# A change to a kernel

A Trainium2 kernel in Tile. Each change is traced through the code before it is run; then its result is given, and at the end why.

## The reference

~~~python
import numpy as np
import jax
import jax.numpy as jnp
def _softmax(x, axis=-1):
    return jax.nn.softmax(x, axis=axis)
def _gelu(x):
    return jax.nn.gelu(x, approximate=True)
def _silu(x):
    return jax.nn.silu(x)
def _sigmoid(x):
    return jax.nn.sigmoid(x)
def _layernorm(x, axis=-1, eps=1e-05):
    m = jnp.mean(x, axis=axis, keepdims=True)
    v = jnp.var(x, axis=axis, keepdims=True)
    return (x - m) / jnp.sqrt(v + eps)
def _scatter_add(tgt, idx, src, axis=0):
    return tgt.at[idx].add(src)
def _segment_sum(src, seg, n):
    return jax.ops.segment_sum(src, seg, n)
kernel_name = 'mk_sandwich_d1_jaxref_r4_050e3d'
def setup_inputs(seed: int=0):
    np.random.seed(seed)
    _w = jnp.asarray
    def _L0_attn_setup():
        import jax, jax.numpy as jnp
        import numpy as np
        H = 1024
        D = H // 4
        key = jax.random.key(seed)
        k1, k2, k3, k4, k5 = jax.random.split(key, 5)
        x = jax.random.normal(k1, (4, 1024, H), dtype=jnp.float32)
        s_in = 1.0 / np.sqrt(H)
        Wqkv = jax.random.normal(k2, (H, 3 * D), dtype=jnp.float32) * s_in
        bqkv = jax.random.normal(k3, (3 * D,), dtype=jnp.float32) * 0.01
        Wo = jax.random.normal(k4, (D, H), dtype=jnp.float32) * (1.0 / np.sqrt(D))
        bo = jax.random.normal(k5, (H,), dtype=jnp.float32) * 0.01
        return {'x': x, 'Wqkv': Wqkv, 'bqkv': bqkv, 'Wo': Wo, 'bo': bo}
    _L0_attn_in = _L0_attn_setup()
    def _L0_ffn_setup():
        import jax, jax.numpy as jnp
        import numpy as np
        D = 1024
        F = 2752
        B, S = (4, 512)
        key = jax.random.key(seed)
        k_x, k_g, k_u, k_d = jax.random.split(key, 4)
        scale = 0.02
        return {'x': jax.random.normal(k_x, (B, S, D), dtype=jnp.float32), 'W_gate': jax.random.normal(k_g, (F, D), dtype=jnp.float32) * scale, 'W_up': jax.random.normal(k_u, (F, D), dtype=jnp.float32) * scale, 'W_down': jax.random.normal(k_d, (D, F), dtype=jnp.float32) * scale}
    _L0_ffn_in = _L0_ffn_setup()
    _d = {'L0_attn_x': _L0_attn_in['x'], 'L0_attn_Wqkv': _L0_attn_in['Wqkv'], 'L0_attn_bqkv': _L0_attn_in['bqkv'], 'L0_attn_Wo': _L0_attn_in['Wo'], 'L0_attn_bo': _L0_attn_in['bo'], 'L0_ffn_W_gate': _L0_ffn_in['W_gate'], 'L0_ffn_W_up': _L0_ffn_in['W_up'], 'L0_ffn_W_down': _L0_ffn_in['W_down']}
    _x0 = _d['L0_attn_x']
    _d['L0_attn_x'] = jax.random.normal(jax.random.fold_in(jax.random.key(seed), 1), (1, 2048, 1024), dtype=_x0.dtype)
    del _x0
    return _d
def reference(L0_attn_x, L0_attn_Wqkv, L0_attn_bqkv, L0_attn_Wo, L0_attn_bo, L0_ffn_W_gate, L0_ffn_W_up, L0_ffn_W_down):
    def _L0_attn_ref(x, Wqkv, bqkv, Wo, bo):
        import jax, jax.numpy as jnp
        import numpy as np
        H = 1024
        D = H // 4
        B, S, C = x.shape
        d = C // 4
        qkv = jnp.einsum('bsc,cf->bsf', x, Wqkv) + bqkv
        qkv = qkv.reshape(B, S, 3, d)
        q, k, v = (qkv[:, :, 0], qkv[:, :, 1], qkv[:, :, 2])
        scale = 1.0 / jnp.sqrt(jnp.float32(d)).astype(x.dtype)
        attn = jnp.einsum('bqd,bkd->bqk', q, k) * scale
        attn = jax.nn.softmax(attn, axis=-1)
        out = jnp.einsum('bqk,bkd->bqd', attn, v)
        return jnp.einsum('bqd,dc->bqc', out, Wo) + bo
    def _L0_ffn_ref(x, W_gate, W_up, W_down):
        import jax, jax.numpy as jnp
        import numpy as np
        D = 1024
        F = 2752
        B, S = (4, 512)
        out_shape = x.shape[:-1] + (W_down.shape[0],)
        xt = x.reshape(-1, x.shape[-1])
        up = xt @ W_up.T
        gate = jax.nn.silu(xt @ W_gate.T)
        y = gate * up @ W_down.T
        return y.reshape(out_shape)
    x = L0_attn_x
    x = x + _layernorm(_L0_attn_ref(_layernorm(x, axis=-1), L0_attn_Wqkv, L0_attn_bqkv, L0_attn_Wo, L0_attn_bo), axis=-1)
    x = x + _layernorm(_L0_ffn_ref(_layernorm(x, axis=-1), L0_ffn_W_gate, L0_ffn_W_up, L0_ffn_W_down), axis=-1)
    return x
_drawn_inputs = setup_inputs
def setup_inputs(seed=0):
    import zlib
    import numpy as np
    out = dict(_drawn_inputs(seed))
    spreads = {}
    factors = {}
    for name, (base, spread) in spreads.items():
        noise = np.random.default_rng([zlib.crc32(name.encode()), seed]).standard_normal(out[name].shape)
        drawn = base * np.exp(spread * noise) if base else spread * noise
        out[name] = jnp.asarray(drawn.astype(out[name].dtype))
    for name, factor in factors.items():
        out[name] = (out[name] * factor).astype(out[name].dtype)
    return out
~~~

## The kernel

This version passes the check below.

~~~python
from contextlib import ExitStack
import concourse.bass as bass
import concourse.tile as tile
from concourse import mybir
from concourse.masks import make_identity
from concourse._compat import with_exitstack
F32 = mybir.dt.float32
F32R = mybir.dt.float32r
AF = mybir.ActivationFunctionType
ALU = mybir.AluOpType
AX = mybir.AxisListType
PSUM = bass.MemoryType.PSUM
P = 128
T = 2048
C = 1024
D = 256
F = 2752
NT = T // P
NC_ = C // P
G = 512
NG = T // G
TB = G // P
FB = F // P
FR = F - FB * P
NKB = T // P
EPS = 1e-5
@with_exitstack
def block_kernel(ctx, tc, x, wqk, wv, bqk, bv, wo, bo, wgu, wlast, wd, out):
    nc = tc.nc
    def pool(name, side=None, **kw):
        return tc.alloc_tile_pool(name=name, bufs=1, side=side, reuse_waits="tile", **kw)
    def tl(p, shape, dt, name):
        return p.tile(shape, dt, tag=name, name=name, bufs=1)
    cpool = pool("const")
    ident = tl(cpool, [P, P], F32, "ident")
    make_identity(nc, ident)
    bqk_s = tl(cpool, [P, 4], F32, "bqk_s")
    bv_s = tl(cpool, [P, D], F32, "bv_s")
    bo_s = tl(cpool, [P, C], F32, "bo_s")
    mhalf = tl(cpool, [P, 1], F32, "mhalf")
    nc.vector.memset(mhalf, -0.5)
    NSM = 12
    small = [tl(cpool, [P, 32], F32, f"small{i}") for i in range(NSM)]
    small_n = [0]
    def small_tile():
        small_n[0] += 1
        return small[small_n[0] % NSM]
    bank_pool = pool("banks", space=PSUM)
    bank = [tl(bank_pool, [P, 512], F32, f"bank{i}") for i in range(8)]
    dram = ctx.enter_context(tc.tile_pool(name="dram", bufs=1, space=bass.MemoryType.DRAM))
    q_d = [tl(dram, [P, 2, G], F32, f"q_d{g}") for g in range(NG)]
    x1_d = [tl(dram, [P, C], F32, f"x1_d{t}") for t in range(NT)]
    def f32(ap):
        return ap.bitcast(F32)
    def split(hi, lo, src):
        nc.scalar.copy(hi, src)
        nc.vector.tensor_tensor(lo, src, f32(hi), ALU.subtract)
    def norm_stats(halves):
        s = small_tile()
        for i, h in enumerate(halves):
            nc.vector.bn_stats(s[:, 6 * i : 6 * i + 6], h)
        nc.vector.bn_aggr(s[:, 12:14], s[:, 0:12])
        nc.gpsimd.tensor_scalar(s[:, 14:15], s[:, 13:14], EPS, None, ALU.add)
        nc.gpsimd.tensor_tensor(s[:, 15:16], s[:, 14:15], mhalf, ALU.pow)
        return s[:, 12:13], s[:, 15:16], s
    def norm_rows(t):
        m, r, _ = norm_stats([t[:, 0:512], t[:, 512:1024]])
        nc.vector.tensor_scalar(t, t, m, r, ALU.subtract, ALU.mult)
    def transpose_rows(t, dst, tb, banks):
        for hf in range(2):
            b = banks[hf]
            for j in range(4):
                cb = 4 * hf + j
                nc.tensor.transpose(b[:, j * P : (j + 1) * P], t[:, cb * P : (cb + 1) * P], ident)
            src = b.rearrange("p (j t) -> p j t", j=4)
            cols = slice(tb * P, (tb + 1) * P)
            split(dst[:, 4 * hf : 4 * hf + 4, 0, cols], dst[:, 4 * hf : 4 * hf + 4, 1, cols], src)
    def mm3(o, w, m, first, last):
        nc.tensor.matmul(o, w[0], m[0], start=first, stop=False)
        nc.tensor.matmul(o, w[0], m[1], start=False, stop=False)
        nc.tensor.matmul(o, w[1], m[0], start=False, stop=last)
    kpool = pool("k")
    kT = [[tl(kpool, [P, 2, G], F32R, f"k{d}_{g}") for g in range(NG)] for d in range(2)]
    vpool = pool("v")
    vt = [tl(vpool, [P, 2, D], F32R, f"v{k}") for k in range(NKB)]
    f1 = pool("f1")
    xin = [tl(f1, [P, C], F32, f"xin{i}") for i in range(3)]
    wraw = [tl(f1, [P, 8, P], F32, f"wraw{i}") for i in range(2)]
    qst = [tl(f1, [P, G], F32, f"qst{i}") for i in range(2)]
    r1 = pool("r1")
    xT = [tl(r1, [P, 8, 2, G], F32R, f"xT{i}") for i in range(2)]
    wqk_s = [tl(r1, [P, 8, 2, P], F32R, f"wqk{i}") for i in range(4)]
    wv_s = tl(r1, [P, 8, 2, D], F32R, "wv_s")
    def load_x(t):
        nc.sync.dma_start(xin[t % 3], x[t * P : (t + 1) * P, :])
    nc.scalar.dma_start(bqk_s, bqk)
    for t in range(3):
        load_x(t)
    raw_n = [0]
    def load_wqk(i):
        r = wraw[raw_n[0] % 2]
        raw_n[0] += 1
        nc.scalar.dma_start(r, wqk[i])
        split(wqk_s[i][:, :, 0, :], wqk_s[i][:, :, 1, :], r)
    def load_wv(i):
        r = wraw[raw_n[0] % 2]
        raw_n[0] += 1
        rr = r.rearrange("p a b -> p (a b)").rearrange("p (d f) -> p d f", f=D)
        nc.scalar.dma_start(rr, wv[:, 4 * i : 4 * i + 4, :])
        split(wv_s[:, 4 * i : 4 * i + 4, 0, :], wv_s[:, 4 * i : 4 * i + 4, 1, :], rr)
    def prep1(t, banks):
        norm_rows(xin[t % 3])
        transpose_rows(xin[t % 3], xT[(t // TB) % 2], t % TB, banks)
        if t + 3 < NT:
            load_x(t + 3)
    def qk(g, i, b):
        xg = xT[g % 2]
        for c in range(8):
            mm3(b, (wqk_s[i][:, c, 0, :], wqk_s[i][:, c, 1, :]), (xg[:, c, 0, :], xg[:, c, 1, :]), c == 0, c == 7)
        if i < 2:
            dst = kT[i][g]
            nc.scalar.activation(dst[:, 0, :], b, AF.Identity, bias=bqk_s[:, i : i + 1])
            nc.vector.scalar_tensor_tensor(dst[:, 1, :], b, bqk_s[:, i : i + 1], f32(dst[:, 0, :]), ALU.add, ALU.subtract)
        else:
            s = qst[i % 2]
            nc.scalar.activation(s, b, AF.Identity, bias=bqk_s[:, i : i + 1])
            nc.sync.dma_start(q_d[g][:, i - 2, :], s)
    def v_block(g, tb, b):
        xg = xT[g % 2]
        cols = slice(tb * P, (tb + 1) * P)
        for c in range(8):
            nc.tensor.matmul(b, xg[:, c, 0, cols], wv_s[:, c, :, :].rearrange("p a f -> p (a f)"), start=(c == 0), stop=False)
            nc.tensor.matmul(b[:, D:], xg[:, c, 1, cols], wv_s[:, c, 0, :], start=False, stop=(c == 7))
        dst = vt[g * TB + tb]
        s = vst[tb % 2]
        nc.vector.tensor_tensor(s, b[:, :D], bv_s, ALU.add)
        nc.vector.tensor_tensor(s, b[:, D:], s, ALU.add)
        split(dst[:, 0, :], dst[:, 1, :], s)
    vst = [tl(cpool, [P, D], F32, f"vst{i}") for i in range(2)]
    qs = [tl(cpool, [P, 2, 2, P], F32R, f"qs{i}") for i in range(2)]
    qraw = [tl(cpool, [P, 2, P], F32, f"qraw{i}") for i in range(2)]
    for tb in range(TB):
        prep1(tb, (bank[2 * (tb % 2)], bank[2 * (tb % 2) + 1]))
        if tb < 4:
            load_wqk(tb)
    load_wv(0)
    load_wv(1)
    nc.scalar.dma_start(bv_s, bv.partition_broadcast(P))
    nc.scalar.dma_start(bo_s, bo.partition_broadcast(P))
    def q_load(i):
        nc.sync.dma_start(qraw[i % 2], q_d[i // TB][:, :, (i % TB) * P : (i % TB + 1) * P])
        q = qs[i % 2]
        nc.gpsimd.tensor_copy(q[:, 0, :, :], qraw[i % 2])
        nc.gpsimd.tensor_tensor(q[:, 1, :, :], qraw[i % 2], f32(q[:, 0, :, :]), ALU.subtract)
    def scores(i):
        q = qs[i % 2]
        for kc in range(4):
            for d in range(2):
                k = kT[d][kc]
                mm3(bank[kc], (q[:, 0, d, :], q[:, 1, d, :]), (k[:, 0, :], k[:, 1, :]), d == 0, d == 1)
    for g in range(NG):
        for i in range(4):
            qk(g, i, bank[4 + i % 2])
            if g + 1 < NG:
                prep1((g + 1) * TB + i, (bank[2 * (i % 2)], bank[2 * (i % 2) + 1]))
        if g == NG - 1:
            q_load(0)
            q_load(1)
            scores(0)
        for tb in range(TB):
            v_block(g, tb, bank[6 + tb % 2])
    r1.release()
    f1.release()
    wpool = pool("wffn", side="right")
    NW = 3
    wt = [tl(wpool, [P, 8, 2, P], F32R, f"wt{i}") for i in range(NW)]
    wdt = [tl(wpool, [P, 2, 512], F32R, f"wdt{i}") for i in range(3)]
    wr = [tl(wpool, [P, 8, P], F32, f"wr{i}") for i in range(2)]
    wdr = [tl(wpool, [P, 512], F32, f"wdr{i}") for i in range(2)]
    w_n, wd_n = [0], [0]
    def load_w(src):
        i = w_n[0]
        w_n[0] += 1
        r, w = wr[i % 2], wt[i % NW]
        nc.sync.dma_start(r, src)
        split(w[:, :, 0, :], w[:, :, 1, :], r)
        return w
    def load_wd(fb, half):
        i = wd_n[0]
        wd_n[0] += 1
        r, w = wdr[i % 2], wdt[i % 3]
        n = P if fb < FB else FR
        nc.sync.dma_start(r[:n, :], wd[fb * P : fb * P + n, half * 512 : half * 512 + 512])
        if fb < FB:
            split(w[:, 0, :], w[:, 1, :], r)
        else:
            split(w[0:FR, 0, :], w[FR : 2 * FR, 0, :], r[:FR, :])
        return w
    r2 = pool("r2")
    pt = [tl(r2, [P, 2, 4, P], F32R, f"pt{i}") for i in range(8)]
    oT = [tl(r2, [P, 2, 2, P], F32R, f"oT{i}") for i in range(2)]
    wo_s = [tl(r2, [P, 2, C], F32R, f"wo{i}") for i in range(2)]
    f2 = pool("f2")
    pe_ = [tl(f2, [P, T], F32, f"p{i}") for i in range(2)]
    xr = [tl(f2, [P, C], F32, f"xr{i}") for i in range(2)]
    at = tl(f2, [P, C], F32, "at")
    o_s = [tl(f2, [P, D], F32, f"o{i}") for i in range(2)]
    for d in range(2):
        nc.scalar.dma_start(xr[d], wo[d * P : (d + 1) * P, :])
        split(wo_s[d][:, 0, :], wo_s[d][:, 1, :], xr[d])
    sums = {}
    def softmax(i):
        s = small_tile()
        for kc in range(4):
            nc.vector.tensor_reduce(s[:, kc : kc + 1], bank[kc], AX.X, ALU.max)
        nc.vector.tensor_reduce(s[:, 4:5], s[:, 0:4], AX.X, ALU.max)
        nc.vector.tensor_scalar(s[:, 5:6], s[:, 4:5], -1.0 / 16.0, None, ALU.mult)
        for kc in range(4):
            nc.scalar.activation(
                pe_[i % 2][:, kc * 512 : (kc + 1) * 512], bank[kc], AF.Exp,
                bias=s[:, 5:6], scale=1.0 / 16.0, accum_out=s[:, 8 + kc : 9 + kc],
            )
        nc.vector.tensor_reduce(s[:, 12:13], s[:, 8:12], AX.X, ALU.add)
        nc.vector.reciprocal(s[:, 13:14], s[:, 12:13])
        sums[i] = s[:, 13:14]
    def transp_p(i):
        for j in range(4):
            b = bank[4 + j % 2]
            for k in range(4):
                kb = 4 * j + k
                nc.tensor.transpose(b[:, k * P : (k + 1) * P], pe_[i % 2][:, kb * P : (kb + 1) * P], ident)
            t = pt[(4 * i + j) % 8]
            split(t[:, 0, :, :], t[:, 1, :, :], b.rearrange("p (k q) -> p k q", k=4))
    def attend(i):
        b = bank[6]
        for kb in range(NKB):
            t = pt[(4 * i + kb // 4) % 8]
            nc.tensor.matmul(b, t[:, 0, kb % 4, :], vt[kb].rearrange("p a f -> p (a f)"), start=(kb == 0), stop=False)
            nc.tensor.matmul(b[:, D:], t[:, 1, kb % 4, :], vt[kb][:, 0, :], start=False, stop=(kb == NKB - 1))
        o = o_s[i % 2]
        nc.scalar.activation(o, b[:, D:], AF.Copy, scale=sums[i])
        nc.vector.scalar_tensor_tensor(o, b[:, :D], sums[i], o, ALU.mult, ALU.add)
    def transp_o(i):
        b = bank[7]
        for d in range(2):
            nc.tensor.transpose(b[:, d * P : (d + 1) * P], o_s[i % 2][:, d * P : (d + 1) * P], ident)
        t = oT[i % 2]
        split(t[:, 0, :, :], t[:, 1, :, :], b[:, :D].rearrange("p (d q) -> p d q", d=2))
    def proj_o(i):
        xt = xr[i % 2]
        nc.sync.dma_start(xt, x[i * P : (i + 1) * P, :])
        t = oT[i % 2]
        for h in range(2):
            b = bank[6 + h]
            cols = slice(h * 512, h * 512 + 512)
            for d in range(2):
                mm3(b, (t[:, 0, d, :], t[:, 1, d, :]), (wo_s[d][:, 0, cols], wo_s[d][:, 1, cols]), d == 0, d == 1)
            nc.vector.tensor_tensor(at[:, cols], b, bo_s[:, cols], ALU.add)
        m, r, s = norm_stats([at[:, 0:512], at[:, 512:1024]])
        nc.gpsimd.tensor_scalar(s[:, 16:17], m, r, -1.0, ALU.mult, ALU.mult)
        nc.scalar.activation(at, at, AF.Identity, bias=s[:, 16:17], scale=r)
        nc.gpsimd.tensor_tensor(xt, xt, at, ALU.add)
        nc.sync.dma_start(x1_d[i], xt)
    softmax(0)
    for i in range(1, NT):
        scores(i)
        softmax(i)
        if i + 1 < NT:
            q_load(i + 1)
        if i >= 2:
            transp_o(i - 2)
        transp_p(i - 1)
        if i >= 2:
            proj_o(i - 2)
        attend(i - 1)
    gu = {}
    gu[0] = (load_w(wgu[0, 0]), load_w(wgu[0, 1]))
    transp_o(NT - 2)
    transp_p(NT - 1)
    proj_o(NT - 2)
    attend(NT - 1)
    transp_o(NT - 1)
    proj_o(NT - 1)
    f2.release()
    r2.release()
    vpool.release()
    kpool.release()
    r3 = pool("r3")
    xT3 = tl(r3, [P, 8, 2, G], F32R, "xT3")
    f3 = pool("f3")
    xi = [tl(f3, [P, C], F32, f"xi{i}") for i in range(2)]
    xo = [tl(f3, [P, C], F32, f"xo{i}") for i in range(2)]
    y0 = [tl(f3, [P, 512], F32, f"y0_{i}") for i in range(4)]
    hs = [tl(f3, [P, G], F32, f"hs{i}") for i in range(3)]
    r4 = pool("r4")
    ht = [tl(r4, [P, 2, G], F32R, f"h{i}") for i in range(FB + 1)]
    nc.vector.memset(f32(ht[FB]), 0.0)
    def prep3(t, banks):
        xt = xi[t % 2]
        nc.sync.dma_start(xt, x1_d[t])
        norm_rows(xt)
        transpose_rows(xt, xT3, t % TB, banks)
    def gemm_gu(w, b):
        for c in range(8):
            mm3(b, (w[:, c, 0, :], w[:, c, 1, :]), (xT3[:, c, 0, :], xT3[:, c, 1, :]), c == 0, c == 7)
    h_n = [0]
    def gate_up(fb, mm, step):
        s = hs[h_n[0] % 3]
        h_n[0] += 1
        h = ht[fb]
        if fb < FB:
            bg, bu = mm[(2 * step) % 4], mm[(2 * step + 1) % 4]
            gemm_gu(gu[fb][0], bg)
            gemm_gu(gu[fb][1], bu)
            nc.scalar.activation(s, bg, AF.Silu)
            nc.vector.tensor_tensor(s, bu, s, ALU.mult)
            split(h[:, 0, :], h[:, 1, :], s)
        else:
            b = mm[(2 * step) % 4]
            gemm_gu(gu[fb][0], b)
            nc.scalar.activation(s[:FR, :], b[:FR, :], AF.Silu)
            nc.vector.tensor_tensor(s[:FR, :], b[FR : 2 * FR, :], s[:FR, :], ALU.mult)
            nc.scalar.copy(h[:FR, 0, :], s[:FR, :])
            nc.vector.tensor_copy(h[FR : 2 * FR, 0, :], s[:FR, :])
            nc.vector.tensor_tensor(h[:FR, 1, :], s[:FR, :], f32(h[:FR, 0, :]), ALU.subtract)
    def down(fb, w, acc):
        h = ht[fb]
        for tb in range(TB):
            cols = slice(tb * P, (tb + 1) * P)
            if fb < FB:
                mm3(acc[tb], (h[:, 0, cols], h[:, 1, cols]), (w[:, 0, :], w[:, 1, :]), fb == 0, False)
            else:
                nc.tensor.matmul(acc[tb], h[:, 0, cols], w[:, 0, :], start=False, stop=False)
                nc.tensor.matmul(acc[tb], h[:, 1, cols], w[:, 0, :], start=False, stop=True)
    for tb in range(TB):
        prep3(tb, (bank[2 * (tb % 2)], bank[2 * (tb % 2) + 1]))
    for g in range(NG):
        mm = bank[0:4] if g % 2 == 0 else bank[4:8]
        acc = bank[4:8] if g % 2 == 0 else bank[0:4]
        for fb in range(FB + 1):
            if fb not in gu:
                gu[fb] = (load_w(wgu[fb, 0]), load_w(wgu[fb, 1])) if fb < FB else (load_w(wlast),)
            gate_up(fb, mm, fb)
            if fb > 0:
                down(fb - 1, load_wd(fb - 1, 0), acc)
        gu = {}
        down(FB, load_wd(FB, 0), acc)
        for tb in range(TB):
            nc.vector.tensor_copy(y0[tb], acc[tb])
        for fb in range(FB + 1):
            down(fb, load_wd(fb, 1), mm)
            if g + 1 < NG and fb >= 4 and fb % 4 == 0 and fb // 4 <= TB:
                tb = fb // 4 - 1
                prep3((g + 1) * TB + tb, (acc[2 * (tb % 2)], acc[2 * (tb % 2) + 1]))
        if g + 1 < NG:
            gu[0] = (load_w(wgu[0, 0]), load_w(wgu[0, 1]))
        for tb in range(TB):
            t = g * TB + tb
            xt = xo[t % 2]
            nc.sync.dma_start(xt, x1_d[t])
            m, r, s = norm_stats([y0[tb], mm[tb]])
            nc.gpsimd.tensor_scalar(s[:, 16:17], m, r, -1.0, ALU.mult, ALU.mult)
            z = hs[h_n[0] % 3]
            h_n[0] += 1
            nc.scalar.activation(z, mm[tb], AF.Identity, bias=s[:, 16:17], scale=r)
            nc.vector.tensor_scalar(y0[tb], y0[tb], m, r, ALU.subtract, ALU.mult)
            nc.vector.tensor_tensor(xt[:, 512:], xt[:, 512:], z, ALU.add)
            nc.gpsimd.tensor_tensor(xt[:, :512], xt[:, :512], y0[tb], ALU.add)
            nc.sync.dma_start(out[t * P : (t + 1) * P, :], xt)
    r4.release()
    f3.release()
    r3.release()
    wpool.release()
    bank_pool.release()
    cpool.release()
def kernel(L0_attn_x, L0_attn_Wqkv, L0_attn_bqkv, L0_attn_Wo, L0_attn_bo, L0_ffn_W_gate, L0_ffn_W_up, L0_ffn_W_down):
    import numpy as np
    import concourse.bacc as bacc
    from concourse.bass_utils import run_bass_kernel_spmd
    def blocks(w):
        return w.reshape(NC_, P, -1, P).transpose(2, 1, 0, 3)
    x, w, b = np.asarray(L0_attn_x), np.asarray(L0_attn_Wqkv), np.asarray(L0_attn_bqkv)
    wgt, wut = np.asarray(L0_ffn_W_gate).T, np.asarray(L0_ffn_W_up).T
    arrays = {
        "x": x.reshape(T, C),
        "wqk": blocks(np.concatenate([w[:, D : 2 * D], w[:, :D]], axis=1)),
        "wv": w[:, 2 * D :].reshape(NC_, P, D).transpose(1, 0, 2),
        "bqk": np.concatenate([b[D : 2 * D], b[:D]]).reshape(4, P).T,
        "bv": b[2 * D :],
        "wo": np.asarray(L0_attn_Wo),
        "bo": np.asarray(L0_attn_bo),
        "wgu": np.stack([blocks(wgt[:, : FB * P]), blocks(wut[:, : FB * P])], axis=1),
        "wlast": blocks(np.concatenate([wgt[:, FB * P :], wut[:, FB * P :]], axis=1))[0],
        "wd": np.asarray(L0_ffn_W_down).T,
    }
    arrays = {n: np.ascontiguousarray(a) for n, a in arrays.items()}
    nc = bacc.Bacc("TRN2", target_bir_lowering=False, num_devices=1, dynamic_dma_scratch_size=2048)
    args = [nc.dram_tensor(n, a.shape, mybir.dt.from_np(a.dtype), kind="ExternalInput").ap() for n, a in arrays.items()]
    out = nc.dram_tensor("out", (T, C), F32, kind="ExternalOutput").ap()
    with tile.TileContext(nc) as tc:
        block_kernel(tc, *args, out)
    r = run_bass_kernel_spmd(nc, [arrays], core_ids=[0])
    return r.results[0]["out"].reshape(x.shape)
~~~

## The check

Each version is built for the chip and then run in the instruction-level simulator with its race detector on. The run must end, and the outputs must be finite and agree with the reference within bounds. A version can fail by a data race, a semaphore race, a deadlock, NaN or inf, wrong values, a read of memory that it has not written, or a refusal by the build. The simulator fills memory that was never written with NaN and refuses most reads of bytes that still belong to an earlier tile. Tile gives a tile its slot at its first write; tiles of one tag take their slots in the order in which the code first writes them, while other ready work may be reordered; a deadlock over slots is found when the kernel is built.

## Change 1, to the kernel above

~~~diff
--- before.py
+++ after.py
@@ -39,7 +39,9 @@
     bo_s = tl(cpool, [P, C], F32, "bo_s")
     mhalf = tl(cpool, [P, 1], F32, "mhalf")
     nc.vector.memset(mhalf, -0.5)
-    NSM = 12
+    ones = tl(cpool, [P, 2], F32, "ones")
+    nc.vector.memset(ones, 1.0)
+    NSM = 10
     small = [tl(cpool, [P, 32], F32, f"small{i}") for i in range(NSM)]
     small_n = [0]
     def small_tile():
@@ -50,15 +52,27 @@
     dram = ctx.enter_context(tc.tile_pool(name="dram", bufs=1, space=bass.MemoryType.DRAM))
     q_d = [tl(dram, [P, 2, G], F32, f"q_d{g}") for g in range(NG)]
     x1_d = [tl(dram, [P, C], F32, f"x1_d{t}") for t in range(NT)]
+    a1 = tl(cpool, [P, 8, 2, 512], F32R, "a1")
+    a2 = tl(cpool, [P, 8, 2, 512], F32R, "a2")
+    f4 = [tl(cpool, [P, C], F32, f"f4_{i}") for i in range(5)]
+    f2 = [tl(cpool, [P, 512], F32, f"f2_{i}") for i in range(5)]
+    rpool = pool("right", side="right")
+    kx = tl(rpool, [P, 8, 2, 512], F32R, "kx")
+    wvo = tl(rpool, [P, 4, 2, 512], F32R, "wvo")
+    qa = tl(rpool, [P, 2, 2, 512], F32R, "qa")
+    def slot(t, i):
+        return t[:, i, :, :]
     def f32(ap):
         return ap.bitcast(F32)
-    def split(hi, lo, src):
+    def split(hi, lo, src, lo_engine=None):
         nc.scalar.copy(hi, src)
-        nc.vector.tensor_tensor(lo, src, f32(hi), ALU.subtract)
+        (lo_engine or nc.vector).tensor_tensor(lo, src, f32(hi), ALU.subtract)
     def norm_stats(halves):
         s = small_tile()
         for i, h in enumerate(halves):
             nc.vector.bn_stats(s[:, 6 * i : 6 * i + 6], h)
+        return norm_finish(s)
+    def norm_finish(s):
         nc.vector.bn_aggr(s[:, 12:14], s[:, 0:12])
         nc.gpsimd.tensor_scalar(s[:, 14:15], s[:, 13:14], EPS, None, ALU.add)
         nc.gpsimd.tensor_tensor(s[:, 15:16], s[:, 14:15], mhalf, ALU.pow)
@@ -79,35 +93,29 @@
         nc.tensor.matmul(o, w[0], m[0], start=first, stop=False)
         nc.tensor.matmul(o, w[0], m[1], start=False, stop=False)
         nc.tensor.matmul(o, w[1], m[0], start=False, stop=last)
-    kpool = pool("k")
-    kT = [[tl(kpool, [P, 2, G], F32R, f"k{d}_{g}") for g in range(NG)] for d in range(2)]
-    vpool = pool("v")
-    vt = [tl(vpool, [P, 2, D], F32R, f"v{k}") for k in range(NKB)]
-    f1 = pool("f1")
-    xin = [tl(f1, [P, C], F32, f"xin{i}") for i in range(3)]
-    wraw = [tl(f1, [P, 8, P], F32, f"wraw{i}") for i in range(2)]
-    qst = [tl(f1, [P, G], F32, f"qst{i}") for i in range(2)]
-    r1 = pool("r1")
-    xT = [tl(r1, [P, 8, 2, G], F32R, f"xT{i}") for i in range(2)]
-    wqk_s = [tl(r1, [P, 8, 2, P], F32R, f"wqk{i}") for i in range(4)]
-    wv_s = tl(r1, [P, 8, 2, D], F32R, "wv_s")
+    def kT(d, g):
+        return slot(kx, 4 * d + g)
+    vt = a1.rearrange("p a b c -> p (a b c)").rearrange("p (k h d) -> p k h d", h=2, d=D)
+    xin, wraw, qst = f4[0:3], f4[3:5], f2[0:2]
+    vst = [f2[2][:, 0:D], f2[2][:, D:]]
+    wv_s = wvo.rearrange("p a b c -> p (a b c)").rearrange("p (k h d) -> p k h d", h=2, d=D)
+    wqk_pool = pool("wqk", side="right")
+    wqk_s = [tl(wqk_pool, [P, 8, 2, P], F32R, f"wqk{i}") for i in range(4)]
+    x0_pool = pool("x0")
+    xT = [tl(x0_pool, [P, 8, 2, G], F32R, "xT0"), a2]
     def load_x(t):
         nc.sync.dma_start(xin[t % 3], x[t * P : (t + 1) * P, :])
-    nc.scalar.dma_start(bqk_s, bqk)
-    for t in range(3):
-        load_x(t)
     raw_n = [0]
     def load_wqk(i):
-        r = wraw[raw_n[0] % 2]
+        r = wraw[raw_n[0] % 2].rearrange("p (c f) -> p c f", f=P)
         raw_n[0] += 1
         nc.scalar.dma_start(r, wqk[i])
         split(wqk_s[i][:, :, 0, :], wqk_s[i][:, :, 1, :], r)
     def load_wv(i):
-        r = wraw[raw_n[0] % 2]
+        r = wraw[raw_n[0] % 2].rearrange("p (c f) -> p c f", f=D)
         raw_n[0] += 1
-        rr = r.rearrange("p a b -> p (a b)").rearrange("p (d f) -> p d f", f=D)
-        nc.scalar.dma_start(rr, wv[:, 4 * i : 4 * i + 4, :])
-        split(wv_s[:, 4 * i : 4 * i + 4, 0, :], wv_s[:, 4 * i : 4 * i + 4, 1, :], rr)
+        nc.scalar.dma_start(r, wv[:, 4 * i : 4 * i + 4, :])
+        split(wv_s[:, 4 * i : 4 * i + 4, 0, :], wv_s[:, 4 * i : 4 * i + 4, 1, :], r)
     def prep1(t, banks):
         norm_rows(xin[t % 3])
         transpose_rows(xin[t % 3], xT[(t // TB) % 2], t % TB, banks)
@@ -117,8 +125,8 @@
         xg = xT[g % 2]
         for c in range(8):
             mm3(b, (wqk_s[i][:, c, 0, :], wqk_s[i][:, c, 1, :]), (xg[:, c, 0, :], xg[:, c, 1, :]), c == 0, c == 7)
-        if i < 2:
-            dst = kT[i][g]
+        if i < 2 or g == 0:
+            dst = kT(i, g) if i < 2 else qa[:, i - 2, :, :]
             nc.scalar.activation(dst[:, 0, :], b, AF.Identity, bias=bqk_s[:, i : i + 1])
             nc.vector.scalar_tensor_tensor(dst[:, 1, :], b, bqk_s[:, i : i + 1], f32(dst[:, 0, :]), ALU.add, ALU.subtract)
         else:
@@ -131,64 +139,202 @@
         for c in range(8):
             nc.tensor.matmul(b, xg[:, c, 0, cols], wv_s[:, c, :, :].rearrange("p a f -> p (a f)"), start=(c == 0), stop=False)
             nc.tensor.matmul(b[:, D:], xg[:, c, 1, cols], wv_s[:, c, 0, :], start=False, stop=(c == 7))
-        dst = vt[g * TB + tb]
+        k = g * TB + tb
         s = vst[tb % 2]
         nc.vector.tensor_tensor(s, b[:, :D], bv_s, ALU.add)
         nc.vector.tensor_tensor(s, b[:, D:], s, ALU.add)
-        split(dst[:, 0, :], dst[:, 1, :], s)
-    vst = [tl(cpool, [P, D], F32, f"vst{i}") for i in range(2)]
-    qs = [tl(cpool, [P, 2, 2, P], F32R, f"qs{i}") for i in range(2)]
-    qraw = [tl(cpool, [P, 2, P], F32, f"qraw{i}") for i in range(2)]
+        split(vt[:, k, 0, :], vt[:, k, 1, :], s)
+    load_x(0)
+    load_wv(0)
+    load_x(1)
+    load_wv(1)
+    load_x(2)
+    nc.scalar.dma_start(bv_s, bv.partition_broadcast(P))
+    nc.scalar.dma_start(bqk_s, bqk)
     for tb in range(TB):
         prep1(tb, (bank[2 * (tb % 2)], bank[2 * (tb % 2) + 1]))
-        if tb < 4:
-            load_wqk(tb)
-    load_wv(0)
-    load_wv(1)
-    nc.scalar.dma_start(bv_s, bv.partition_broadcast(P))
+        load_wqk(tb)
+        v_block(0, tb, bank[6 + tb % 2])
     nc.scalar.dma_start(bo_s, bo.partition_broadcast(P))
-    def q_load(i):
-        nc.sync.dma_start(qraw[i % 2], q_d[i // TB][:, :, (i % TB) * P : (i % TB + 1) * P])
-        q = qs[i % 2]
-        nc.gpsimd.tensor_copy(q[:, 0, :, :], qraw[i % 2])
-        nc.gpsimd.tensor_tensor(q[:, 1, :, :], qraw[i % 2], f32(q[:, 0, :, :]), ALU.subtract)
-    def scores(i):
-        q = qs[i % 2]
-        for kc in range(4):
-            for d in range(2):
-                k = kT[d][kc]
-                mm3(bank[kc], (q[:, 0, d, :], q[:, 1, d, :]), (k[:, 0, :], k[:, 1, :]), d == 0, d == 1)
+    NS = 23
+    NPS = 8
+    qraw = f4[4].rearrange("p (d q) -> p d q", d=2)
+    qs, st, ps = [qa, None], [None] * NS, [None] * NPS
+    mx, mxb, acc = f2[0], f2[1], f2[2:4]
+    mb = f2[4]
+    oT = a2[:, 0:2, :, :]
+    xr, at = f4[0:2], f4[2:4]
+    wo_s = wvo.rearrange("p a b c -> p (a b c)").rearrange("p (d h c) -> p d h c", d=2, h=2)
+    def stile(g, kb):
+        return st[(16 * g + kb + 5) % NS]
+    def pslot(g, kb):
+        return ps[(16 * g + kb) % NPS]
+    def q_load(g):
+        nc.sync.dma_start(qraw, q_d[g])
+        q = qs[g % 2]
+        nc.gpsimd.tensor_copy(q[:, :, 0, :], qraw)
+        nc.gpsimd.tensor_tensor(q[:, :, 1, :], qraw, f32(q[:, :, 0, :]), ALU.subtract)
+    def scores(g, kb):
+        b = bank[kb % 4]
+        q = qs[g % 2]
+        cols = slice((kb % 4) * P, (kb % 4 + 1) * P)
+        for d in range(2):
+            k = kT(d, kb // 4)
+            mm3(b, (k[:, 0, cols], k[:, 1, cols]), (q[:, d, 0, :], q[:, d, 1, :]), d == 0, d == 1)
+        nc.scalar.copy(stile(g, kb), b)
+        if kb == 1:
+            nc.vector.tensor_tensor(mx, b, stile(g, 0), ALU.max)
+        elif kb > 1:
+            nc.vector.tensor_tensor(mx, b, mx, ALU.max)
+    def max_rows(g, b):
+        for j in range(4):
+            nc.tensor.transpose(b[:, j * P : (j + 1) * P], mx[:, j * P : (j + 1) * P], ident)
+        s = small_tile()
+        nc.vector.tensor_reduce(s[:, 0:4], b.rearrange("p (j k) -> p j k", j=4), AX.X, ALU.max)
+        nc.vector.tensor_copy(mxb.rearrange("p (j k) -> p j k", j=4), s[:, 0:4].unsqueeze(2).to_broadcast([P, 4, P]))
+    def max_cols(g, b):
+        for j in range(4):
+            nc.tensor.transpose(b[:, j * P : (j + 1) * P], mxb[:, j * P : (j + 1) * P], ident)
+        nc.scalar.copy(mb, b)
+    def soft(g, kb):
+        s, p = stile(g, kb), pslot(g, kb)
+        nc.vector.tensor_tensor(s, s, mb, ALU.subtract)
+        nc.scalar.activation(s, s, AF.Exp, scale=1.0 / 16.0)
+        split(p[:, 0, :], p[:, 1, :], s)
+        if kb == 1:
+            nc.gpsimd.tensor_tensor(acc[g % 2], s, stile(g, 0), ALU.add)
+        elif kb > 1:
+            nc.gpsimd.tensor_tensor(acc[g % 2], s, acc[g % 2], ALU.add)
+    def attend(g, kb):
+        p = pslot(g, kb)
+        for d in range(2):
+            cols = slice(d * P, (d + 1) * P)
+            mm3(bank[4 + d], (vt[:, kb, 0, cols], vt[:, kb, 1, cols]), (p[:, 0, :], p[:, 1, :]), kb == 0, kb == NKB - 1)
+    def attend_out():
+        for d in range(2):
+            split(oT[:, d, 0, :], oT[:, d, 1, :], bank[4 + d])
+    def proj(g):
+        b = bank[4]
+        for tb in range(TB):
+            nc.tensor.matmul(b[:, 2 * tb : 2 * tb + 2], acc[g % 2][:, tb * P : (tb + 1) * P], ones, start=True, stop=True)
+        rs = small_tile()
+        nc.vector.reciprocal(rs[:, 0:8], b[:, 0:8])
+        for tb in range(TB):
+            i = g * TB + tb
+            xt, a = xr[tb % 2], at[tb % 2]
+            nc.sync.dma_start(xt, x[i * P : (i + 1) * P, :])
+            for h in range(2):
+                b = bank[(6, 0, 2, 6)[tb] + h]
+                cols = slice(h * 512, h * 512 + 512)
+                tok = slice(tb * P, (tb + 1) * P)
+                for d in range(2):
+                    mm3(b, (oT[:, d, 0, tok], oT[:, d, 1, tok]), (wo_s[:, d, 0, cols], wo_s[:, d, 1, cols]), d == 0, d == 1)
+                nc.vector.scalar_tensor_tensor(a[:, cols], b, rs[:, 2 * tb : 2 * tb + 1], bo_s[:, cols], ALU.mult, ALU.add)
+            m, r, s = norm_stats([a[:, 0:512], a[:, 512:1024]])
+            nc.gpsimd.tensor_scalar(s[:, 16:17], m, r, -1.0, ALU.mult, ALU.mult)
+            nc.scalar.activation(a, a, AF.Identity, bias=s[:, 16:17], scale=r)
+            nc.gpsimd.tensor_tensor(xt, xt, a, ALU.add)
+            nc.sync.dma_start(x1_d[i], xt)
     for g in range(NG):
         for i in range(4):
             qk(g, i, bank[4 + i % 2])
             if g + 1 < NG:
                 prep1((g + 1) * TB + i, (bank[2 * (i % 2)], bank[2 * (i % 2) + 1]))
-        if g == NG - 1:
-            q_load(0)
-            q_load(1)
-            scores(0)
-        for tb in range(TB):
-            v_block(g, tb, bank[6 + tb % 2])
-    r1.release()
-    f1.release()
-    wpool = pool("wffn", side="right")
-    NW = 3
-    wt = [tl(wpool, [P, 8, 2, P], F32R, f"wt{i}") for i in range(NW)]
-    wdt = [tl(wpool, [P, 2, 512], F32R, f"wdt{i}") for i in range(3)]
-    wr = [tl(wpool, [P, 8, P], F32, f"wr{i}") for i in range(2)]
-    wdr = [tl(wpool, [P, 512], F32, f"wdr{i}") for i in range(2)]
+        if 0 < g < NG - 1:
+            for tb in range(TB):
+                v_block(g, tb, bank[6 + tb % 2])
+    x0_pool.release()
+    wqk_pool.release()
+    spool = pool("s")
+    qp_pool = pool("qp", side="right")
+    qb = tl(qp_pool, [P, 2, 2, 512], F32R, "qb")
+    p01 = tl(qp_pool, [P, 2, 2, 512], F32R, "p01")
+    s2pool = pool("s2", side="right")
+    for i in range(NS):
+        st[i] = tl(s2pool if i < 7 else spool, [P, 512], F32, f"st{i}")
+    qs[1] = qb
+    for i in range(NPS):
+        ps[i] = slot(p01, i) if i < 2 else slot(a2, i)
+    for kb in range(NKB):
+        scores(0, kb)
+    q_load(1)
+    for tb in range(TB):
+        v_block(NG - 1, tb, bank[6 + tb % 2])
+        if tb == 1:
+            max_rows(0, bank[4])
+        if tb == 3:
+            max_cols(0, bank[5])
+    for d in range(2):
+        nc.scalar.dma_start(xr[d], wo[d * P : (d + 1) * P, :])
+        split(wo_s[:, d, 0, :], wo_s[:, d, 1, :], xr[d])
+    def prep3(t, banks):
+        xt = xi[t % 2]
+        nc.sync.dma_start(xt, x1_d[t])
+        norm_rows(xt)
+        transpose_rows(xt, kx, t % TB, banks)
+    for g in range(NG):
+        done = 0
+        if g + 1 < NG:
+            for kb in range(NKB):
+                scores(g + 1, kb)
+                if g > 0 and kb == 2:
+                    max_rows(g, bank[6])
+                if g > 0 and kb == 4:
+                    max_cols(g, bank[7])
+                if kb >= 5 and done < NPS:
+                    soft(g, done)
+                    done += 1
+            if g + 2 < NG:
+                q_load(g + 2)
+        else:
+            s2pool.release()
+            s3pool = pool("s3", side="right")
+            xi = [tl(s3pool, [P, C], F32, f"xi{i}") for i in range(2)]
+            ht20 = tl(s3pool, [P, 2, 512], F32R, "ht20")
+            max_rows(g, bank[6])
+            max_cols(g, bank[7])
+            while done < NPS:
+                soft(g, done)
+                done += 1
+        if g > 0:
+            proj(g - 1)
+        for kb in range(NKB):
+            attend(g, kb)
+            if done < NKB:
+                soft(g, done)
+                done += 1
+            if g == NG - 1 and kb % 3 == 1 and kb < 12:
+                tb = kb // 3
+                prep3(tb, (bank[2 * (tb % 2)], bank[2 * (tb % 2) + 1]))
+        attend_out()
+    spool.release()
+    spool = pool("p3")
+    NW = 4
+    NR = 3
+    wt = [tl(spool, [P, 8, 2, P], F32R, f"wt{i}") for i in range(2)]
+    wt += [t.rearrange("p a b c -> p (a b c)").rearrange("p (c h f) -> p c h f", h=2, f=P) for t in (qb, p01)]
+    ht21 = tl(spool, [P, 2, 512], F32R, "ht21")
+    wdt = [tl(spool, [P, 2, 512], F32R, "wdt0"), slot(qa, 0), slot(qa, 1)]
+    wr = [f4[4]] + [tl(spool, [P, C], F32, f"wr{i}") for i in range(1, NR)]
+    wdr = f2[3:5]
+    hs = f2[0:3]
+    xo = xr
+    y0 = [at[i // 2][:, (i % 2) * 512 : (i % 2) * 512 + 512] for i in range(4)]
+    ht = [slot(a1, i) for i in range(8)] + [slot(a2, i) for i in range(8)] + [slot(wvo, i) for i in range(4)] + [ht20, ht21]
     w_n, wd_n = [0], [0]
     def load_w(src):
         i = w_n[0]
         w_n[0] += 1
-        r, w = wr[i % 2], wt[i % NW]
+        r, w = wr[i % NR].rearrange("p (c f) -> p c f", f=P), wt[i % NW]
         nc.sync.dma_start(r, src)
         split(w[:, :, 0, :], w[:, :, 1, :], r)
         return w
-    def load_wd(fb, half):
+    def load_wd(fb, half, w=None):
         i = wd_n[0]
         wd_n[0] += 1
-        r, w = wdr[i % 2], wdt[i % 3]
+        r = wdr[i % 2]
+        if w is None:
+            w = wdt[i % 3]
         n = P if fb < FB else FR
         nc.sync.dma_start(r[:n, :], wd[fb * P : fb * P + n, half * 512 : half * 512 + 512])
         if fb < FB:
@@ -196,110 +342,11 @@
         else:
             split(w[0:FR, 0, :], w[FR : 2 * FR, 0, :], r[:FR, :])
         return w
-    r2 = pool("r2")
-    pt = [tl(r2, [P, 2, 4, P], F32R, f"pt{i}") for i in range(8)]
-    oT = [tl(r2, [P, 2, 2, P], F32R, f"oT{i}") for i in range(2)]
-    wo_s = [tl(r2, [P, 2, C], F32R, f"wo{i}") for i in range(2)]
-    f2 = pool("f2")
-    pe_ = [tl(f2, [P, T], F32, f"p{i}") for i in range(2)]
-    xr = [tl(f2, [P, C], F32, f"xr{i}") for i in range(2)]
-    at = tl(f2, [P, C], F32, "at")
-    o_s = [tl(f2, [P, D], F32, f"o{i}") for i in range(2)]
-    for d in range(2):
-        nc.scalar.dma_start(xr[d], wo[d * P : (d + 1) * P, :])
-        split(wo_s[d][:, 0, :], wo_s[d][:, 1, :], xr[d])
-    sums = {}
-    def softmax(i):
-        s = small_tile()
-        for kc in range(4):
-            nc.vector.tensor_reduce(s[:, kc : kc + 1], bank[kc], AX.X, ALU.max)
-        nc.vector.tensor_reduce(s[:, 4:5], s[:, 0:4], AX.X, ALU.max)
-        nc.vector.tensor_scalar(s[:, 5:6], s[:, 4:5], -1.0 / 16.0, None, ALU.mult)
-        for kc in range(4):
-            nc.scalar.activation(
-                pe_[i % 2][:, kc * 512 : (kc + 1) * 512], bank[kc], AF.Exp,
-                bias=s[:, 5:6], scale=1.0 / 16.0, accum_out=s[:, 8 + kc : 9 + kc],
-            )
-        nc.vector.tensor_reduce(s[:, 12:13], s[:, 8:12], AX.X, ALU.add)
-        nc.vector.reciprocal(s[:, 13:14], s[:, 12:13])
-        sums[i] = s[:, 13:14]
-    def transp_p(i):
-        for j in range(4):
-            b = bank[4 + j % 2]
-            for k in range(4):
-                kb = 4 * j + k
-                nc.tensor.transpose(b[:, k * P : (k + 1) * P], pe_[i % 2][:, kb * P : (kb + 1) * P], ident)
-            t = pt[(4 * i + j) % 8]
-            split(t[:, 0, :, :], t[:, 1, :, :], b.rearrange("p (k q) -> p k q", k=4))
-    def attend(i):
-        b = bank[6]
-        for kb in range(NKB):
-            t = pt[(4 * i + kb // 4) % 8]
-            nc.tensor.matmul(b, t[:, 0, kb % 4, :], vt[kb].rearrange("p a f -> p (a f)"), start=(kb == 0), stop=False)
-            nc.tensor.matmul(b[:, D:], t[:, 1, kb % 4, :], vt[kb][:, 0, :], start=False, stop=(kb == NKB - 1))
-        o = o_s[i % 2]
-        nc.scalar.activation(o, b[:, D:], AF.Copy, scale=sums[i])
-        nc.vector.scalar_tensor_tensor(o, b[:, :D], sums[i], o, ALU.mult, ALU.add)
-    def transp_o(i):
-        b = bank[7]
-        for d in range(2):
-            nc.tensor.transpose(b[:, d * P : (d + 1) * P], o_s[i % 2][:, d * P : (d + 1) * P], ident)
-        t = oT[i % 2]
-        split(t[:, 0, :, :], t[:, 1, :, :], b[:, :D].rearrange("p (d q) -> p d q", d=2))
-    def proj_o(i):
-        xt = xr[i % 2]
-        nc.sync.dma_start(xt, x[i * P : (i + 1) * P, :])
-        t = oT[i % 2]
-        for h in range(2):
-            b = bank[6 + h]
-            cols = slice(h * 512, h * 512 + 512)
-            for d in range(2):
-                mm3(b, (t[:, 0, d, :], t[:, 1, d, :]), (wo_s[d][:, 0, cols], wo_s[d][:, 1, cols]), d == 0, d == 1)
-            nc.vector.tensor_tensor(at[:, cols], b, bo_s[:, cols], ALU.add)
-        m, r, s = norm_stats([at[:, 0:512], at[:, 512:1024]])
-        nc.gpsimd.tensor_scalar(s[:, 16:17], m, r, -1.0, ALU.mult, ALU.mult)
-        nc.scalar.activation(at, at, AF.Identity, bias=s[:, 16:17], scale=r)
-        nc.gpsimd.tensor_tensor(xt, xt, at, ALU.add)
-        nc.sync.dma_start(x1_d[i], xt)
-    softmax(0)
-    for i in range(1, NT):
-        scores(i)
-        softmax(i)
-        if i + 1 < NT:
-            q_load(i + 1)
-        if i >= 2:
-            transp_o(i - 2)
-        transp_p(i - 1)
-        if i >= 2:
-            proj_o(i - 2)
-        attend(i - 1)
     gu = {}
     gu[0] = (load_w(wgu[0, 0]), load_w(wgu[0, 1]))
-    transp_o(NT - 2)
-    transp_p(NT - 1)
-    proj_o(NT - 2)
-    attend(NT - 1)
-    transp_o(NT - 1)
-    proj_o(NT - 1)
-    f2.release()
-    r2.release()
-    vpool.release()
-    kpool.release()
-    r3 = pool("r3")
-    xT3 = tl(r3, [P, 8, 2, G], F32R, "xT3")
-    f3 = pool("f3")
-    xi = [tl(f3, [P, C], F32, f"xi{i}") for i in range(2)]
-    xo = [tl(f3, [P, C], F32, f"xo{i}") for i in range(2)]
-    y0 = [tl(f3, [P, 512], F32, f"y0_{i}") for i in range(4)]
-    hs = [tl(f3, [P, G], F32, f"hs{i}") for i in range(3)]
-    r4 = pool("r4")
-    ht = [tl(r4, [P, 2, G], F32R, f"h{i}") for i in range(FB + 1)]
+    proj(NG - 1)
+    xT3 = kx
     nc.vector.memset(f32(ht[FB]), 0.0)
-    def prep3(t, banks):
-        xt = xi[t % 2]
-        nc.sync.dma_start(xt, x1_d[t])
-        norm_rows(xt)
-        transpose_rows(xt, xT3, t % TB, banks)
     def gemm_gu(w, b):
         for c in range(8):
             mm3(b, (w[:, c, 0, :], w[:, c, 1, :]), (xT3[:, c, 0, :], xT3[:, c, 1, :]), c == 0, c == 7)
@@ -332,8 +379,6 @@
             else:
                 nc.tensor.matmul(acc[tb], h[:, 0, cols], w[:, 0, :], start=False, stop=False)
                 nc.tensor.matmul(acc[tb], h[:, 1, cols], w[:, 0, :], start=False, stop=True)
-    for tb in range(TB):
-        prep3(tb, (bank[2 * (tb % 2)], bank[2 * (tb % 2) + 1]))
     for g in range(NG):
         mm = bank[0:4] if g % 2 == 0 else bank[4:8]
         acc = bank[4:8] if g % 2 == 0 else bank[0:4]
@@ -367,10 +412,10 @@
             nc.vector.tensor_tensor(xt[:, 512:], xt[:, 512:], z, ALU.add)
             nc.gpsimd.tensor_tensor(xt[:, :512], xt[:, :512], y0[tb], ALU.add)
             nc.sync.dma_start(out[t * P : (t + 1) * P, :], xt)
-    r4.release()
-    f3.release()
-    r3.release()
-    wpool.release()
+    spool.release()
+    s3pool.release()
+    qp_pool.release()
+    rpool.release()
     bank_pool.release()
     cpool.release()
 def kernel(L0_attn_x, L0_attn_Wqkv, L0_attn_bqkv, L0_attn_Wo, L0_attn_bo, L0_ffn_W_gate, L0_ffn_W_up, L0_ffn_W_down):
~~~

### Trace

1. The diff by hunk.
   - It adds `ones` and cuts `NSM` from 12 to 10.
   - It adds tiles `a1`, `a2`, `f4`, `f2` in `cpool` and `kx`, `wvo`, `qa` on the right. `split` gains an engine argument and `norm_finish` is split off.
   - Phase 1: `kT`, `vt`, `wv_s`, `vst`, `xin`, `wraw`, `qst` become views. `xT` is a new tile plus `a2`. Group 0 of q stays in `qa`.
   - `v_block(0, tb)` moves into the first loop, and `v_block(3, tb)` moves out of the group loop and stays after the first scores.
   - Attention is now transposed: `scores`, `max_rows`, `max_cols`, `soft`, `attend`, `proj`, with `NS = 23` score tiles `st`, `NPS = 8` slots `ps`, and banks 0-7.
   - `prep3` moves into the last attention group. FFN tiles become views of the older ones, and the releases are reordered.

2. Space, in bytes per partition.
   - `cpool`: ident 512, bqk 32, bv 1024, bo 4096, mhalf 32, ones 32, small 1280, a1 and a2 65536, f4 20480, f2 10240. The sum is 103264.
   - `rpool`: 32768 + 16384 + 8192 = 57344. Together 160608.
   - Phase 1 adds wqk 32768 and xT0 32768, giving 226144. With 2048 of DMA scratch taken from 229376, the room is 227328, so it fits by 1184 if nothing else is reserved.
   - Attention: 160608 + 16384 + 23 × 2048 = 224096.
   - FFN: 160608 + 16384 + 12288 + 32768 = 222048.
   - All three fit on these figures. Any reserve of the builder is not printed.

3. Pool order. Left is cpool, x0, s, p3. Right is rpool, wqk, qp, s2, s3. Each release takes the top of its side: `wqk_pool.release()` comes before qp opens, and `s2pool.release()` before s3 opens. The stack order holds.

4. Does `v_block(3, tb)` lose its input when `x0_pool` is released? Group 3 reads `xT[1]`, which is `a2` in `cpool`. The views `ps[2..7]` and `oT` over `a2` are first written by `soft` and `attend_out`, later in the code. `wo_s` over `wvo` is also written after the last `v_block`. Tile orders these by access.

5. Layout of q. `qk` writes `qa[:, i - 2, 0/1, :]`, which is (d, hi/lo). `q_load` writes `q[:, :, 0, :]` and `q[:, :, 1, :]`, and `scores` reads `q[:, d, 0, :]`. They agree. `q_d[0]` is neither written nor read.

6. `max_rows` timing. In the loop for g = 1, `scores(2, 1)` executes `tensor_tensor(mx, b, stile(g, 0), ALU.max)` and so restarts `mx` before `max_rows(1, bank[6])` at kb == 2. Is group 1 then shifted by the wrong maximum? Yes: it gets the maximum of the first three key blocks of group 2. Softmax does not change under any per-query shift, provided numerator and denominator share it. `mb` is set at kb == 4, before the first `soft(g, 0)` at kb == 5, and is not rewritten until all 16 `soft(g, .)` are emitted. Scaled scores have spread near 1, so no exp overflows. The oddity is harmless.

7. Reuse of the score slots, `st[(16 * g + kb + 5) % NS]` with NS = 23. `scores(g+1, kb)` has index 16(g+1)+kb and shares its slot with index 16g + kb − 7, that is, with (g, kb−7) for kb ≥ 7.
   - `if kb >= 5 and done < NPS` emits soft(g,0) at kb 5, soft(g,1) at 6, and so on to soft(g,7) at 12. Then `done` is 8 and it stops.
   - kb = 7: scores overwrites (g,0). soft(g,0) and soft(g,1), the latter reading `stile(g, 0)` for the sum, are already emitted. Fine.
   - kb = 14: overwrites (g,7), used at kb 12. Fine.
   - kb = 15: overwrites (g,8), whose `soft` comes only in the attend loop.

8. Numbers for g = 0. `stile(0, 8)` is (0+8+5)%23 = 13, and `stile(1, 15)` is (16+15+5)%23 = 36%23 = 13. It is the same tile. Live count after the scores loop: 16 new blocks plus blocks 8..15 of the old group make 24 tiles, against 23.

9. Does something emit `soft(0, 8)` earlier? The only calls are in the scores loop (guarded by `done < NPS`, with NPS = 8), in the `else` for g = 3, and in the attend loop after `attend(g, kb)`. In the attend loop for g = 0, `attend(0, 0)` is followed by `soft(0, 8)`, after `scores(1, 15)` has run `nc.scalar.copy(stile(g, kb), b)`. Nothing closes the suspicion.

10. Consequence. Tile keeps program order on this tile, so there is no race or deadlock. `soft(0, 8)` reads the group 1, block 15 scores, puts their exp into the weights for key block 8 of group 0, and overwrites the tile in place. `soft(1, 15)` later reads those exponentials as raw scores. The same happens for the pairs (1,8)/(2,15) and (2,8)/(3,15).
    - Each group has at least one of 16 key blocks with unrelated weights. Values of v are close to independent, so attention output is off by roughly a quarter in relative size.
    - The following layernorm scales that output to unit variance, so the error reaches x1 at about 0.2 to 0.3. All values remain finite.

11. `ps` slots. `soft(g, 8)` writes slot 0 after `attend(g, 0)` read it. Eight slots suffice.

12. `acc` sums: `proj(g-1)` reads `acc[(g-1)%2]` before `soft(g+1, .)` reuses it. The matmuls on `ones` write columns 0-7 of bank 4, each with start and stop, so clearing written bits costs nothing. `oT` is read in `proj(g-1)` before `attend_out` of g.

13. Last group. Its slots are (53+kb)%23 = 7..22, all in `spool`, so releasing `s2pool` (0..6) is safe. `prep3` writes `kx` after the last scores. It reads `x1_d[0..3]`, written in `proj(0)`.

14. FFN views. `ht` has 8+8+4+2 = 22 entries, matching FB + 1. `hs`, `wdr`, `y0`, `xo` reuse tiles whose last readers come earlier. `acc` is rebound only after `proj(NG - 1)`.

15. Weighing. The build margin is small but positive on the printed sizes, and no illegal operand was found. The slot clash of steps 7 to 10 occurs on every schedule and yields finite wrong attention weights. The forecast is a build that succeeds and a run that ends with outputs outside the bounds.

Verdict before the run: it gives wrong values (chance of passing: 4 in 100).

### Result

The version gave wrong values.

~~~text
output 0 (1, 2048, 1024): relative error 1.817e-01 (under 2e-2 is asked for); farthest at (0, 1227, 711): 4.387007236480713 for 1.6729509830474854
~~~

## Trying a fix

Steps 7 to 10 found it: relative error 1.817e-01 and 4.387007236480713 for 1.6729509830474854 fit finite wrong weights. Needed is a 24th score tile, offset 7 keeping group 3 off `s2pool`. Step 6's early `mx` restart is the same slip; `max_rows` moves too.

~~~diff
--- before.py
+++ after.py
@@ -157,5 +157,5 @@
         v_block(0, tb, bank[6 + tb % 2])
     nc.scalar.dma_start(bo_s, bo.partition_broadcast(P))
-    NS = 23
+    NS = 24
     NPS = 8
     qraw = f4[4].rearrange("p (d q) -> p d q", d=2)
@@ -167,5 +167,5 @@
     wo_s = wvo.rearrange("p a b c -> p (a b c)").rearrange("p (d h c) -> p d h c", d=2, h=2)
     def stile(g, kb):
-        return st[(16 * g + kb + 5) % NS]
+        return st[(16 * g + kb + 7) % NS]
     def pslot(g, kb):
         return ps[(16 * g + kb) % NPS]
@@ -278,5 +278,5 @@
             for kb in range(NKB):
                 scores(g + 1, kb)
-                if g > 0 and kb == 2:
+                if g > 0 and kb == 0:
                     max_rows(g, bank[6])
                 if g > 0 and kb == 4:
~~~

With 24 tiles, `scores(g + 1, kb)` reuses block kb - 8 of group g; block 7, the last overwritten, is consumed at kb 12. Group 3 takes slots 7 to 22, all in `spool`. Attention grows to 226144 bytes, the same total as phase 1, which was built. `max_rows` at kb 0 reads `mx` before its restart at kb 1. A fault hidden by the wrong weights, or tight space, remains the risk. Chance of passing: 90 in 100.

The patched version passed the check.

The run confirms that the 24-slot ring with offset 7 builds at 226144 bytes and meets the bounds; the patched version was not run on a chip. The ring edits cure the fault and keep the pipeline. The cost is 2048 more bytes per partition. By the code, moving `scores(g + 1, 15)` behind `soft(g, 8)` would spare them, but that was not run. The `max_rows` move was not run alone, and step 6 shows that it was not needed.

## Why change 1 failed

The rule comes from the code: a value must be read before its slot is rewritten. Before the change, the two tiles of `pe_` held one query block each, and `transp_p(i - 1)` was emitted before `softmax(i + 1)` wrote that tile again. A chip would compute the same wrong weights, because the emitted order itself is wrong.

The trace in hindsight. The forecast was right. Steps 7 to 10 decided it, and they hold.

The results settle that the build accepts the sizes, which step 2 left open over an unprinted reserve: 226144 bytes in phase 1, and the same total in attention in the patched version. The values stay finite. Step 10's error size was an estimate for x1; the run measured only the output.

Step 6 named a second oddity, the maximum taken from the next group's first three blocks, and called it harmless. The shift cancels between weights and sum, so the code supports that. The patched version removes the oddity together with the ring fault, so no run shows its effect alone.

To carry over. When a software pipeline keeps tiles in a hand-indexed ring, check for each new write, using the exact trips on which the consumer is emitted, that the last read of the value in its slot comes earlier. Where slots are freed in the order of their writes, it is enough to count at each write the values still to be read, the new one included, and to compare that count with the ring size.
